# A change to a kernel

A Trainium2 kernel in raw Bass. Each change is traced through the code before it is run; then its result is given, and at the end why.

## The inputs

From the reference program:

~~~python
kernel_name = 'mk_seq_postln_d2_jaxref_r8_d6b08e'
~~~

The reference program's inputs, by name, type and shape:

~~~text
L0_attn_embedding: float32 [4, 1024, 128]
L0_attn_Wq: float32 [128, 128]
L0_attn_bq: float32 [128]
L0_attn_Wk: float32 [128, 128]
L0_attn_bk: float32 [128]
L0_attn_Wv: float32 [128, 128]
L0_attn_bv: float32 [128]
L0_attn_Wo: float32 [128, 128]
L0_attn_bo: float32 [128]
L0_ffn_wqkv: float32 [2, 128, 1536]
L0_ffn_q_scale: float32 [2, 64]
L0_ffn_k_scale: float32 [2, 64]
L0_ffn_wo: float32 [2, 512, 128]
L0_ffn_ln_g: float32 [2, 128]
L0_ffn_ln_b: float32 [2, 128]
L0_ffn_w1: float32 [2, 128, 682]
L0_ffn_b1: float32 [2, 682]
L0_ffn_w2: float32 [2, 341, 128]
L0_ffn_b2: float32 [2, 128]
L1_attn_ln_w: float32 [128]
L1_attn_ln_b: float32 [128]
L1_attn_w_q: float32 [128, 128]
L1_attn_w_kv: float32 [128, 256]
L1_attn_w_o: float32 [128, 128]
L1_attn_theta: float32 []
L1_ffn_w_gate: int32 [384, 128]
L1_ffn_w_up: int32 [384, 128]
L1_ffn_w_down: int32 [128, 384]
~~~

## The kernel

This version passes the check below. Parts that the changes do not touch are left out, as marked.

~~~python
from contextlib import ExitStack
import numpy as np
import concourse.bass as bass
from concourse import mybir
ACT = mybir.ActivationFunctionType
ALU = mybir.AluOpType
AX = mybir.AxisListType
F32 = mybir.dt.float32
BF16 = mybir.dt.bfloat16
I32 = mybir.dt.int32
P = 128
B = 4
S = 1024
# ... lines 14 to 16 left out
CH = 512
CT = CH // P
# ... lines 19 to 24 left out
WH = 8
WD = 64
INNER = WH * WD
WINDOW = 64
KEYS = WINDOW + P
PAIRS = WH // 2
HALF = WH // 2
HIDDEN = 341
# ... lines 33 to 41 left out
    def __init__(self, eng, sem, per, i, passed=None):
        self.eng, self.sem, self.per, self.i, self.n, self.passed = eng, sem, per, i, 0, passed
# ... lines 44 to 53 left out
class Scope:
# ... lines 55 to 57 left out
    def sb(self, name, shape, dt=F32):
        return self.ctx.enter_context(self.nc.sbuf_tensor(f"{self.tag}_{name}", shape, dt))
    def ps(self, name, shape, dt=F32):
        return self.ctx.enter_context(self.nc.psum_tensor(f"{self.tag}_{name}", shape, dt))
    def sem(self, name):
        handle = self.nc.alloc_semaphore(name=f"{self.tag}_{name}")
        if not self.handles:
            self.signals.callback(self.clear)
        self.handles.append(handle)
        return handle
# ... lines 68 to 71 left out
    def sems(self, name, n=2):
        return [self.sem(f"{name}{k}") for k in range(n)]
# ... lines 74 to 76 left out
class Landing:
    def __init__(self, s, name, per):
        self.sems, self.count = s.sems(name), 16 * per
    def all(self, eng):
        for sem in self.sems:
            eng.wait_ge(sem, self.count)
class Kept:
    LOADS = 8 + 2 * (5 + 14) + 5 + 3
    def __init__(self, nc, ctx, early):
# ... lines 86 to 91 stand in the diff
        self.gain, self.bias = s.sb("gain", [P, 1]), s.sb("bias", [P, 1])
        self.raw = s.sb("raw", [P, 3, 3 * P], I32)
        self.cast = s.sb("cast", [P, 3, 3 * P])
        self.angles_in, self.tables_ready, self.trig_ready, self.rope_ready = (
# ... lines 96 to 101 left out
        self.pos = s.sb("pos", [P, S // P])
        self.basef = s.sb("basef", [P, HD // 2])
        self.hi16 = s.sb("hi16", [P, 1], BF16)
        self.ang = s.sb("ang", [P, 4, S // P, HD // 2])
        self.trig = s.sb("trig", [P, 2, S // P, HD // 2])
        self.rt = s.sb("rt", [P, 4, S // P, HD])
        self.rope = s.sb("rope", [P, 2, S])
# ... lines 109 to 116 left out
        self.mixer_in = {"N": s.sb("N", [P, 2, CT, D]), "HT": s.sb("HT", [P, 2, CH]), "mhalf": s.sb("mhalf", [P, CT]),
                         "stats": s.sb("stats", [P, CT, 6]), "mv": s.sb("mv", [P, 2, 2, CT, 2])}
        self.mixer_in.update({n: s.sb(n, [P, 2, 2, CT]) for n in ("veps", "rstd", "shift")})
# ... lines 120 to 123 left out
        self.wo0 = s.sb("wo0", [P, D])
        self.bo0 = s.sb("bo0", [P, D])
        self.local = [{"wqkv": s.sb(f"wqkv{n}", [P, 3 * INNER]), "wo": s.sb(f"lwo{n}", [P, PAIRS, D]),
                       "scales": s.sb(f"scales{n}", [P, 2, WD]), "tab": s.sb(f"tab{n}", [P, 4, S // P, WD])} for n in range(2)]
# ... lines 128 to 133 stand in the diff
        def bring(dst, src):
            eng.dma_start(dst, src).then_inc(self.arrived, 16)
        if share == 0:
            bring(self.wo0[:, :], a["L0_attn_Wo"])
# ... lines 138 to 172 left out
    def prepare_tables(self, pool, layer):
        pool.wait_ge(self.arrived, 16 * self.LOADS)
        nc, half_d, k = self.nc, WD // 2, self.local[layer]
        for z in range(2):
            cos, sin = k["tab"][:, 2 * z, :, :], k["tab"][:, 2 * z + 1, :, :]
            g = k["scales"][:, z, :].rearrange("p (a d) -> p a d", a=1)
            nc.gpsimd.tensor_tensor(cos, cos, g.broadcast_to([P, S // P, WD]), ALU.mult).then_inc(self.ready, 1)
# ... lines 180 to 245 left out
    def spread_rows(self, pool):
        pool.wait_ge(self.rope_ready, 8)
        for z in range(2):
            one = self.rt[:, z].rearrange("p t (a d) -> p t a d", a=1)
            self.nc.gpsimd.tensor_copy(self.rows[:, z], one.broadcast_to([P, S // P, H, HD])).then_inc(self.spread, 1)
# ... lines 251 to 338 left out
        last = nc.vector.bn_stats(stats[:, t, :], x[:, t, :])
# ... lines 340 to 342 left out
        last = nc.vector.bn_aggr(mv[:, t, :], stats[:, t, :])
    st.then_wait(last)
    return nc.vector.tensor_scalar(veps[:, :], mv[:, :, 1], EPS, None, ALU.add)
def phase_l0_project(nc, s, kept, a, x, wq, bq, wk, bk, wv, bv, q_parts, k_parts, v_all, zero_rows, zeros_d, operands):
    CHUNKS = T // CH
    BATCHES = B - 1
    Q, K, V = operands
    SCALE = float(HD) ** -0.5
    with s.ctx:
        ident, bvr = kept.ident, kept.mixer_in["N"][:, 0, 0, :]
        w = {n: s.sb("w" + n, [P, D]) for n in "qkv"}
        bias = {n: s.sb("b" + n, [P, 1]) for n in "qk"}
        bqs = s.sb("bqs", [P, 1])
        X = s.sb("X", [P, 2, CT, D])
        XT = s.sb("XT", [P, 2, CH])
# ... lines 358 to 365 stand in the diff
        cleared = s.sem("cleared")
        first_in, batch_in = s.sem("first_in"), s.sem("batch_in")
        x_in = s.sems("x_in")
        x_turned = s.sem("x_turned")
        xt_ready = s.sem("xt_ready")
        made = {n: s.sem("made" + n) for n in "qkv"}
        taken = {n: s.sem("taken" + n) for n in "qkv"}
        split = {n: s.sem("split" + n) for n in "qk"}
        stored = {n: s.sems("stored" + n) for n in "qk"}
        dve_step = s.sem("dve_step")
        with nc.Block() as block:
            RUNS = [(0, 3), (3, 2), (5, 1)]
            def keys_of(eng, b, signal, cols=slice(0, S)):
                for part, (band, n) in enumerate(RUNS):
                    first = GROUP_ROWS * (b // GB) + band * HD
                    of_head = k_parts[part:part + 1, 0:HD, b * S + cols.start:b * S + cols.stop]
# ... lines 382 to 402 left out
            def _(sp):
# ... lines 404 to 439 left out
                sp.wait_ge(batch_in, 16 * (2 * len(RUNS) * B - 2 * len(RUNS)))
                sp.wait_ge(zeroed, 16 * len(zero_rows))
            @block.tensor
            def _(pe):
# ... lines 444 to 450 left out
                def project(c):
                    pe.wait_ge(xt_ready, c + 1)
                    for n in "qk":
                        if c > 1:
                            pe.wait_ge(taken[n], c - 1)
                        nc.tensor.matmul(pM[n][c % 2][:, :], w[n][:, :], XT[:, c % 2, :], start=True, stop=True).then_inc(made[n], 1)
# ... lines 457 to 463 left out
                    last.then_inc(made["v"], 1)
# ... lines 465 to 473 left out
            def _(act):
# ... lines 475 to 478 left out
                def take_turned(c):
                    act.wait_ge(x_turned, c + 1)
                    if c > 1:
                        act.wait_ge(made["v"], c - 1)
                    nc.scalar.copy(XT[:, c % 2, :], pT[c % 2][:, :]).then_inc(xt_ready, 1)
# ... lines 484 to 488 left out
                for c in range(CHUNKS):
                    j = c % 2
                    for n, b, scale in (("q", bqs, SCALE), ("k", bias["k"], 1.0)):
                        act.wait_ge(made[n], c + 1)
# ... lines 493 to 498 left out
                    act.wait_ge(made["v"], c + 1)
# ... lines 500 to 540 left out
class ProjectTail:
# ... lines 542 to 544 left out
    def __init__(self, nc, s, kept, attn, x_in_d, x_out_d, landing, following, pX, pS):
        self.nc, self.kept, self.attn, self.landing, self.following = nc, kept, attn, landing, following
# ... lines 547 to 549 left out
        self.room, self.AT = kept.mixer_in, kept.mixer_in["HT"]
        self.pX, self.pY = pX, [None] * self.HALF + [pS[y // 2][:, y % 2, :] for y in range(4)]
        self.x_in = s.sems("x_in", len(self.ORDER))
        (self.half_set, self.turned, self.at_ready, self.made, self.biased, self.added, self.var_ready, self.rstd_ready,
         self.shift_ready, self.normed, self.stats_step, self.stats_passed) = (
            s.sem(n) for n in "half_set turned at_ready made biased added var_ready rstd_ready shift_ready z_normed stats_step stats_passed".split())
    def banks(self, slot):
        for i in range(self.HALF):
            self.pY[i] = self.pX[slot][:, :]
        return [self.pX[(slot + 1) % 3], self.pX[(slot + 2) % 3]]
# ... lines 560 to 562 left out
    def store(self, sp):
        for i, c in enumerate(self.ORDER):
            if i == 2:
                sp.wait_ge(self.landing.sems[0], 16)
                self.following.load(sp)
            sp.wait_ge(self.normed, i + 1)
            sp.dma_start(self.out_rows[c // 2, c % 2], self.chunks[:, c]).then_inc(self.landing.sems[i % 2], 16)
    def gpsimd(self, pool):
        r = self.room
        nc = self.nc
        nc.gpsimd.memset(r["mhalf"][:, :], -0.5).then_inc(self.half_set, 1)
# ... lines 574 to 578 left out
        for i in range(len(self.ORDER)):
# ... lines 580 to 583 left out
            nc.gpsimd.tensor_tensor(r["rstd"][:, 0, j], r["veps"][:, 0, j], r["mhalf"][:, :], ALU.pow).then_inc(self.rstd_ready, 1)
    def turn(self, pe, i, pT):
        c = self.ORDER[i]
        if i > 1:
            pe.wait_ge(self.at_ready, i - 1)
        for t in range(CT):
            last = self.nc.tensor.transpose(pT[i % 2][:, t * P:(t + 1) * P], self.attn[:, c * CT + t, :], self.kept.ident[:, :])
        last.then_inc(self.turned, 1)
    def project(self, pe, i):
        pe.wait_ge(self.at_ready, i + 1)
# ... lines 594 to 598 left out
        last.then_inc(self.made, 1)
    def take(self, eng, copy, i, pT):
        eng.wait_ge(self.turned, i + 1)
        if i > 1:
            eng.wait_ge(self.made, i - 1)
        copy(self.AT[:, i % 2, :], pT[i % 2][:, :]).then_inc(self.at_ready, 1)
# ... lines 605 to 618 left out
    def add(self, dve, i):
        r, j, x = self.room, i % 2, self.chunks[:, self.ORDER[i]]
        dve.wait_ge(self.made, i + 1)
        dve.wait_ge(self.biased, i + 1)
        self.nc.vector.tensor_tensor(x, self.pY[i].rearrange("p (t d) -> p t d", t=CT), x, ALU.add).then_inc(self.added, 1)
# ... lines 624 to 687 left out
def phase_l0_heads(nc, s, ended, kept, a, q_parts, k_parts, v_all, attn, operands, x_out_d, landing, following):
    UNITS = 2 * H
    NT = S // P
    HQ = S // 2
# ... lines 692 to 694 left out
    RING = 3
# ... lines 696 to 701 left out
    with s.ctx:
        ident = kept.ident
        Q, K, V = operands
        E = [s.sb(f"E{j}", [P, B, HQ]) for j in range(SLOTS)]
# ... lines 706 to 709 left out
        negp = [s.sb(f"negp{j}", [MAX_ROWS * ROWS, P], BF16) for j in range(2)]
        O = s.sb("O", [P, HQ])
        OS = s.sb("OS", [P, HQ])
        inv = s.sb("inv", [P, QT, B])
# ... lines 714 to 722 stand in the diff
        exped = s.sems("exped")
        summed = s.sems("summed", SLOTS)
        crossed = s.sem("crossed")
        topped = s.sem("topped")
        folded = s.sems("folded")
        neg_turned = s.sems("neg_turned")
        neg_high = s.sem("neg_high")
        neg_parted = s.sems("neg_parted")
        constants = s.sem("constants")
        neg_split = s.sems("neg_split")
        neg_stored = s.sems("neg_stored")
# ... lines 734 to 752 left out
        class Banks:
            def __init__(self):
                self.at, self.last = 0, ["top"] * RING
            def take(self, kind="top"):
                slot, held = self.at % RING, self.last[-RING]
                back = RING - 1 - sum(k != "top" for k in self.last[len(self.last) - RING:])
                self.at += 1
                self.last.append(kind)
                return slot, held, back
# ... lines 762 to 767 left out
        with nc.Block() as block:
# ... lines 769 to 878 left out
            def _(pe):
                banks = Banks()
                turned = [None, None]
                def bank(kind, tops):
                    slot, held, back = banks.take(kind)
                    if held == "neg":
                        pe.wait_ge(neg_split[turned[0].z], turned[0].h + 1)
                    elif held == "out":
                        pe.wait_ge(o_taken, turned[1].n + 1)
# ... lines 888 to 977 left out
                pT = tail.banks(banks.at % RING)
# ... lines 979 to 988 left out
            def _(act):
                banks = Banks()
# ... lines 991 to 996 left out
                def take_neg(m):
# ... lines 998 to 1001 left out
                    nc.scalar.copy(negp[m.z][:, :], pX[slot][0:MAX_ROWS * ROWS, 0:P]).then_inc(neg_split[m.z], 1)
                def take_out(n):
# ... lines 1004 to 1006 left out
                    nc.scalar.copy(OS[:, :], pX[slot][:, :]).then_inc(o_taken, 1)
# ... lines 1008 to 1010 left out
                def unit(n, before, after, after2):
                    for g in range(NT):
                        act.wait_ge(summed[g % SLOTS], (NT // SLOTS) * n.n + g // SLOTS)
                        for k in range(2):
                            act.wait_ge(scored[k], NT * n.n + g + 1)
                            nc.scalar.activation(E[g % SLOTS][:, 2 * k:2 * k + 2, :], pS[k][:, :, :], ACT.Exp).then_inc(exped[k], 1)
# ... lines 1017 to 1032 left out
                pT = tail.banks(banks.at % RING)
# ... lines 1034 to 1036 left out
            def _(dve):
                banks = Banks()
                def top(m, q):
                    if q == 0:
                        dve.wait_ge(folded[m.z], m.h)
                    for k in range(2):
                        slot, _, _ = banks.take()
                        dve.wait_ge(crossed, TOPS * m.n + 2 * q + k + 1)
                        nc.vector.tensor_reduce(top2[m.z][:, ROW_ORDER[q], k:k + 1], pX[slot][:, :], AX.X, ALU.max).then_inc(topped, 1)
# ... lines 1046 to 1084 left out
class LocalStart:
    def __init__(self, nc, s, kept, x_pad):
        self.nc, self.kept, self.x_pad = nc, kept, x_pad
        tiles = kept.rows[:, :, :, :, :].rearrange("p z t h d -> p z t (h d)")
        self.Hs, self.HT, self.Y = tiles[:, 0, 0:4, :], tiles[:, 1, 0:3, :], tiles[:, 1, 4:6, :]
        self.h_in = s.sems("h_in", 4)
        self.turned, self.ht_ready = s.sem("turned"), s.sem("ht_ready")
# ... lines 1092 to 1096 left out
    def turn(self, pe, bank):
        pe.wait_ge(self.h_in[0], 32)
        self.nc.tensor.transpose(bank[:, 0:P], self.Hs[:, 0, :], self.kept.ident[:, :]).then_inc(self.turned, 1)
    def take(self, act, bank):
        act.wait_ge(self.turned, 1)
        self.nc.scalar.copy(self.HT[:, 0, :], bank[:, 0:P]).then_inc(self.ht_ready, 1)
# ... lines 1103 to 1108 left out
class FfnFeed:
    def __init__(self, nc, room, s, mids, first_rows, weights):
        self.nc, self.mids, self.first_rows, self.weights = nc, mids, first_rows, weights
        self.room = {n: room.sb(n, shape) for n, shape in (
            ("H", [P, 2, CT, D]), ("X0", [P, 2, CT, D]), ("X1", [P, 2, CT, D]), ("HT", [P, 2, CH]), ("mhalf", [P, CT]),
            ("stats", [P, CT, 6]), ("mv", [P, 2, 2, CT, 2]), ("veps", [P, 2, 2, CT]), ("rstd", [P, 2, 2, CT]))}
        self.h_in, self.x_in = s.sems("h_in_f"), s.sems("x_in_f")
        self.mhalf_set, self.in_step, self.stats_passed = s.sem("mhalf_set_f"), s.sem("in_step"), s.sem("stats_passed")
        self.var_in, self.rstd_in, self.h_normed, self.turned, self.ht_ready = (
            s.sem(n) for n in ("var_in", "rstd_in", "h_normed", "turned_f", "ht_ready_f"))
    CHUNKS = T // CH
# ... lines 1120 to 1128 left out
    def load_h(self, sp, n):
        layer, nn = n // self.CHUNKS, n % self.CHUNKS
        if n >= 2:
            sp.wait_ge(self.turned, n - 1)
# ... lines 1133 to 1136 left out
    def load_x(self, sp, n):
        layer, nn = n // self.CHUNKS, n % self.CHUNKS
        for r, x in enumerate(self.residuals(layer)):
            sp.dma_start(self.room[f"X{r}"][:, n % 2], self.rows(x, nn)).then_inc(self.x_in[n % 2], 16)
    def halves(self, pool):
        self.nc.gpsimd.memset(self.room["mhalf"][:, :], -0.5).then_inc(self.mhalf_set, 1)
        pool.wait_ge(self.mhalf_set, 1)
    def power(self, pool, n):
        r = self.room
        pool.wait_ge(self.var_in, n + 1)
        self.nc.gpsimd.tensor_tensor(r["rstd"][:, 0, n % 2], r["veps"][:, 0, n % 2], r["mhalf"][:, :], ALU.pow).then_inc(self.rstd_in, 1)
# ... lines 1148 to 1171 left out
def phase_layers(nc, tensors, signals, kept, start, arrived, feed, pad, into_mixer, ended):
    NT = S // P
    RING = 4
    LAYERS = 2
    ALL = LAYERS * TILES
    CHUNKS = T // CH
    KT = -(-HIDDEN // P)
# ... lines 1179 to 1181 left out
    mhalf = s.sb("mhalf", [P, 2 * WH])
    X = s.sb("X", [P, 2, D])
    Hs, HT, Y = start.Hs, start.HT, start.Y
# ... lines 1185 to 1188 left out
    C = s.sb("C", [P, 2, 2, INNER])
    N = s.sb("N", [P, 2, 2, INNER])
    V = s.sb("V", [P, 2, INNER])
    VA = s.sb("VA", [P, 2, INNER])
    QT = s.sb("QT", [P, PAIRS, P])
    KTT = s.sb("KT", [P, PAIRS, 2, 2, WINDOW])
    nb = s.sb("nb", [P, 2, WH])
    tot, rec = (s.sb(n, [P, WH]) for n in ("tot", "rec"))
    E = s.sb("E", [P, 2, PAIRS, P])
    ET = s.sb("ET", [P, 2, PAIRS, P])
    OT = s.sb("OT", [P, PAIRS, P])
    G = [s.sb(f"G{k}", [P, CH]) for k in range(KT)]
    U = [s.sb(f"U{k}", [P, 2, CH]) for k in range(KT)]
    FY = s.sb("FY", [P, 2, CT, D])
# ... lines 1203 to 1212 stand in the diff
    s = signals
    mhalf_set = s.sem("mhalf_set")
    cleared, least_set = s.sem("cleared"), s.sem("least_set")
    h_in, turned, ht_ready = start.h_in, start.turned, start.ht_ready
    x_in, stored = s.sems("x_in"), s.sems("stored")
    v_low, v_high = s.sems("v_low"), s.sems("v_high")
    (qk_made, v_made, v_ready, squared, summed, clamped, inv_ready, spun,
     added, rotated, qk_turned, q_ready, k_ready, scored, biased, weighed, ot_ready, y_made, y_ready) = (
        s.sem(n) for n in "qk_made v_made v_ready squared summed clamped inv_ready spun "
        "added rotated qk_turned q_ready k_ready scored biased weighed ot_ready y_made y_ready".split())
    exped, inverted, scaled, e_turned, et_ready = (s.sems(n) for n in "exped inverted scaled e_turned et_ready".split())
    made, gated, hid_ready = (s.sem(n) for n in ("made", "gated", "hid_ready"))
    down_made, down_taken, var_out, rstd_out, shift_out, done = (
        s.sem(n) for n in ("down_made", "down_taken", "var_out", "rstd_out", "shift_out", "done"))
    out_step, out_passed, x_summed = (s.sem(n) for n in ("out_step", "out_passed", "x_summed"))
    x_stored = s.sems("x_stored")
# ... lines 1229 to 1238 left out
    class Chunk:
# ... lines 1240 to 1244 left out
        def pair(self, k):
# ... lines 1246 to 1258 left out
        before = [(m, j) for m in range(n, -1, -1) for j in range(KT - 1, -1, -1) if (m, j) < (n, k) and CHUNK[m].pair(j) == p]
# ... lines 1260 to 1263 left out
    def run(layer, n, *ops):
        for op, offset, *rest in ops:
            if 0 <= n + offset < TILES:
                op(Tile(TILES * layer + n + offset), *rest)
# ... lines 1268 to 1271 left out
    with nc.Block() as block:
        @block.sync
        def _(sp):
# ... lines 1275 to 1305 left out
            def store_x(n):
                sp.wait_ge(down_taken, n + 1)
                sp.dma_start(feed.rows(pad["l0"][:, 1:1 + S, :], n), token_rows[:, n]).then_inc(x_stored[n % 2], 16)
# ... lines 1309 to 1349 left out
        def _(pe):
            def turn(t):
                if t.k == 0:
                    return
                pe.wait_ge(h_in[t.ring], 32 * (t.per(RING) + 1))
                reach(pe, ht_ready, t.k)
                if t.kk == 0:
                    n, k = [(m, j) for m in range(CHUNKS) for j in range(KT) if CHUNK[m].pair(j) == 2][-1]
                    pe.wait_ge(hid_ready, KT * n + k + 1)
                    dst = pQK[:, 0, 0:P]
                elif t.kk < 3:
                    if t.layer:
                        pe.wait_ge(feed.ht_ready, CHUNKS * t.layer)
# ... lines 1363 to 1368 left out
                nc.tensor.transpose(dst, Hs[:, t.ring, :], ident[:, :]).then_inc(turned, 1)
            def qk(t):
                pe.wait_ge(ht_ready, t.k + 1)
# ... lines 1372 to 1375 left out
            def v(t):
                reach(pe, v_ready, t.k)
                if t.kk == 0:
                    pe.wait_ge(ht_ready, t.k + 3)
                nc.tensor.matmul(pV[:, :], HT[:, t.turn, :], t.wqkv[:, 2 * INNER:3 * INNER], start=True, stop=True).then_inc(v_made, 1)
# ... lines 1381 to 1458 left out
                nc.tensor.matmul(banks[p][0][0:rows, :], m.wg[:, k * P:k * P + rows], feed.room["HT"][:, m.u, :], start=True, stop=True)
                nc.tensor.matmul(banks[p][1][0:rows, :], m.wu[:, k * P:k * P + rows], feed.room["HT"][:, m.u, :], start=True, stop=True)\
# ... lines 1461 to 1636 left out
        def _(pool):
# ... lines 1638 to 1652 left out
            def root(t):
                pool.wait_ge(clamped, t.k + 1)
                reach(pool, rotated, t.k)
                nc.gpsimd.tensor_tensor(inv[:, :], ss[:, :], mhalf[:, :], ALU.pow).then_inc(inv_ready, 1)
# ... lines 1657 to 1663 left out
            def power_out(n):
# ... lines 1665 to 1667 left out
                nc.gpsimd.tensor_tensor(rstd[:, m.u], veps[:, m.u], feed.room["mhalf"][:, :], ALU.pow).then_inc(rstd_out, 1)
# ... lines 1669 to 1696 left out
        def _(dve):
# ... lines 1698 to 1719 left out
            def take_v(t):
# ... lines 1721 to 1724 left out
                nc.vector.tensor_copy(V[:, t.u, :], pV[:, :]).then_inc(v_ready, 1)
# ... lines 1726 to 1739 left out
            def add_x(t):
# ... lines 1741 to 1743 left out
                nc.vector.tensor_tensor(Y[:, t.u, :], pO[:, 0, :], X[:, t.u, :], ALU.add).then_inc(y_ready, 1)
            def feed_take(n):
                m = CHUNK[n]
                dve.wait_ge(feed.turned, n + 1)
                reach(dve, made, KT * (n - 1))
                nc.vector.tensor_scalar(feed.room["HT"][:, m.u, :], m.turned_in(), m.own[:, 2 * KT:2 * KT + 1], m.own[:, 2 * KT + 1:2 * KT + 2],
                                        ALU.mult, ALU.add).then_inc(feed.ht_ready, 1)
            def hidden(n, k):
                m, rows = CHUNK[n], width[k]
                dve.wait_ge(gated, KT * n + k + 1)
                reach(dve, down_made, n - 1)
                nc.vector.scalar_tensor_tensor(U[k][0:rows, m.u, :], banks[m.pair(k)][1][0:rows, :], m.own[0:rows, KT + k:KT + k + 1],
                                               G[k][0:rows, :], ALU.add, ALU.mult).then_inc(hid_ready, 1)
            def add_rows(n):
# ... lines 1758 to 1763 left out
                nc.vector.tensor_tensor(dst, pY.rearrange("p (t d) -> p t d", t=CT), feed.room["X0"][:, m.u], ALU.add).then_inc(down_taken, 1)
# ... lines 1765 to 1806 left out
            def forward(layer):
# ... lines 1808 to 1838 left out
                if following:
                    run(layer + 1, -1, (spin, 2, 0))
# ... lines 1841 to 1844 left out
                if following:
                    run(layer + 1, -1, (spin, 2, 1), (sum_squares, 2), (take_v, 1), (clamp, 2))
# ... lines 1847 to 1852 left out
                forward(layer)
class IntStart:
    def __init__(self, nc, s, sems, kept, hidden):
        self.nc, self.kept, self.hidden, self.KT = nc, kept, hidden, hidden // P
# ... lines 1857 to 1872 stand in the diff
        if n > 0:
            pe.wait_ge(self.ht_ready, n)
        for t in range(CT):
            last = self.nc.tensor.transpose(bank[:, t * P:(t + 1) * P], self.rows[:, n, t, :], ident[:, :])
        last.then_inc(self.turned, 1)
    def take(self, dve, bank, n=0):
        dve.wait_ge(self.turned, n + 1)
        self.nc.vector.tensor_copy(self.room["HT"][:, n % 2, :], bank).then_inc(self.ht_ready, 1)
def phase_ffn(nc, s, start, ended, kept, weights, c, gate, hidden, ln, norm_out, by_act, x_out_d=None, arrived=None, landing=None, following=None):
    KT = -(-hidden // P)
    width = [min(P, hidden - k * P) for k in range(KT)]
    CHUNKS = T // CH
    with s.ctx:
        ident = kept.ident
        wg, wu, wd = (weights[n] for n in ("wg", "wu", "wd"))
        own = start.own if ln else None
        HT = start.room["HT"]
        token_rows = kept.token_rows[:, :, :].rearrange("p (c t) d -> p c t d", t=CT)
        G = [s.sb(f"G{k}", [P, CH]) for k in range(KT)]
        U = [s.sb(f"U{k}", [P, 2, CH]) for k in range(KT)]
        Y = s.sb("Y", [P, 2, CT, D])
        halves = s.sb("halves", [P, CT])
# ... lines 1895 to 1906 stand in the diff
        stored = landing.sems if landing else None
        y_free = y_taken if norm_out else done
        TERMS = []
        if ln:
            TERMS = [lambda u, r=r: start.room[f"X{r}"][:, u] for r in range(1, len(start.residuals))]
            TERMS.append(lambda u: start.b2r[:, :].rearrange("p (t d) -> p t d", t=1).broadcast_to([P, CT, D]))
        def residual(n):
            return start.room["X0"][:, n % 2] if ln else token_rows[:, n]
        with nc.Block() as block:
# ... lines 1916 to 1946 left out
            def _(pool):
                nc.gpsimd.memset(halves[:, :], -0.5).then_inc(halves_set, 1)
                pool.wait_ge(halves_set, 1)
                def step(n):
# ... lines 1951 to 1957 left out
                    if ln and live(n):
                        pool.wait_ge(start.x_in[u], 16 * len(start.residuals) * (n // 2 + 1))
                        for a, term in enumerate(TERMS):
# ... lines 1961 to 1969 left out
            def _(pe):
                if not ln:
                    pe.wait_ge(start.weights_ready, 3)
                def step(n):
                    u = n % 2
# ... lines 1975 to 1980 stand in the diff
                        nc.tensor.matmul(pU[k][0:m, :], wu[:, k * P:k * P + m], HT[:, u, :], start=True, stop=True)\
                            .then_inc(made[k], 1)
                    if live(n):
                        pe.wait_ge(ht_ready, n + 1)
                        for k in range(KT - 1):
                            up(k)
                    if live(n - 1):
                        for k in range(KT):
                            reach(pe, hid_ready[k], n)
                        reach(pe, y_free, n - 1)
                        for t in range(CT):
                            for k in range(KT):
                                m = width[k]
                                last = nc.tensor.matmul(pY[:, t * P:(t + 1) * P], U[k][0:m, 1 - u, t * P:(t + 1) * P], wd[0:m, k, :],
                                                        start=(k == 0), stop=(k == KT - 1))
# ... lines 1996 to 2003 left out
            def _(act):
                def gate_of(n, k):
                    act.wait_ge(made[k], n + 1)
# ... lines 2007 to 2009 left out
                    nc.scalar.activation(G[k][0:m, :], pG[k][0:m, :], gate, bias=bias, scale=c).then_inc(gated[k], 1)
# ... lines 2011 to 2031 left out
            def _(dve):
                def step(n):
                    u, o, v = n % 2, n - 1, 1 - n % 2
                    def hidden_features(k):
                        m = width[k]
                        dve.wait_ge(gated[k], n + 1)
                        reach(dve, y_made, n - 1)
                        nc.vector.scalar_tensor_tensor(U[k][0:m, u, :], pU[k][0:m, :], own[0:m, KT + k:KT + k + 1] if ln else c,
                                                       G[k][0:m, :], ALU.add if ln else ALU.mult, ALU.mult).then_inc(hid_ready[k], 1)
# ... lines 2041 to 2080 left out
class MixerStart:
    def __init__(self, nc, s, kept):
        self.nc, self.kept, self.room = nc, kept, kept.mixer_in
        self.rows = kept.token_rows[:, :, :].rearrange("p (c t) d -> p c t d", t=CT)
        self.halves_set, self.in_step, self.stats_passed = s.sem("halves_set"), s.sem("in_step"), s.sem("stats_passed")
        self.var_in, self.rstd_in, self.shift_in, self.h_normed, self.turned, self.ht_ready = (
            s.sem(n) for n in ("var_in", "rstd_in", "shift_in", "h_normed", "turned", "ht_ready"))
    def power(self, pool, c):
        r = self.room
        if c == 0:
            self.nc.gpsimd.memset(r["mhalf"][:, :], -0.5).then_inc(self.halves_set, 1)
# ... lines 2092 to 2095 left out
        self.nc.gpsimd.tensor_tensor(r["rstd"][:, 0, c % 2], r["veps"][:, 0, c % 2], r["mhalf"][:, :], ALU.pow).then_inc(self.rstd_in, 1)
# ... lines 2097 to 2109 left out
    def norm(self, act, c):
        r, u = self.room, c % 2
        if c > 1:
            act.wait_ge(self.turned, c - 1)
# ... lines 2114 to 2118 left out
    def turn(self, pe, bank, c=0):
        pe.wait_ge(self.h_normed, c + 1)
        if c > 0:
            pe.wait_ge(self.ht_ready, c)
        for t in range(CT):
            last = self.nc.tensor.transpose(bank[:, t * P:(t + 1) * P], self.room["N"][:, c % 2, t, :], self.kept.ident[:, :])
        last.then_inc(self.turned, 1)
    def take(self, act, bank, c=0):
        act.wait_ge(self.turned, c + 1)
        self.nc.scalar.activation(self.room["HT"][:, c % 2, :], bank[:, :], ACT.Identity, bias=self.kept.bias[:, :], scale=self.kept.gain[:, :])            .then_inc(self.ht_ready, 1)
# ... lines 2129 to 2140 left out
def phase_l1_attention(nc, s, kept, start, following, ended):
# ... lines 2142 to 2145 left out
    CHUNKS = 2 * B
    UP = [0, 4, 2, 6, 1, 5, 3, 7]
    with s.ctx:
        ident, wqkv, wo = kept.ident, kept.wqkv, kept.wo
        X, room = start.rows, start.room
        HT, mhalf, stats, mv, veps, rstd, shift = (room[n] for n in ("HT", "mhalf", "stats", "mv", "veps", "rstd", "shift"))
# ... lines 2152 to 2157 left out
        ZC = s.sb("ZC", [P, 2 * P])
        Z2 = s.sb("Z2", [P, PH, VW])
        OT = s.sb("OT", [P, 2, CH])
        rec = s.sb("rec", [P, 2, CT, PH])
# ... lines 2162 to 2172 stand in the diff
        kv_made, v_taken, k_spun, k_added, fk_ready = (s.sem(n) for n in ("kv_made", "v_taken", "k_spun", "k_added", "fk_ready"))
        z_made, zt_ready, z_turned, zc_ready, z_mixed, z_ready = (
            s.sem(n) for n in ("z_made", "zt_ready", "z_turned", "zc_ready", "z_mixed", "z_ready"))
        o_made, o_turned, rec_ready, a_ready, a_turned, at_ready, y_made, y_taken = (
            s.sem(n) for n in ("o_made", "o_turned", "rec_ready", "a_ready", "a_turned", "at_ready", "y_made", "y_taken"))
        ot_ready = s.sems("ot_ready")
# ... lines 2179 to 2187 left out
        def run(b, *ops):
            for op, j, offset, *rest in ops:
                if 0 <= b + offset < B:
                    op(Chunk(b + offset, j), *rest)
        with nc.Block() as block:
            @block.gpsimd
            def _(pool):
# ... lines 2195 to 2204 left out
                def power_out(m):
                    reach(pool, done, m.c - 1)
                    pool.wait_ge(var_out, m.c + 1)
                    nc.gpsimd.tensor_tensor(rstd[:, 1, m.u], veps[:, 1, m.u], mhalf[:, :], ALU.pow).then_inc(rstd_out, 1)
# ... lines 2209 to 2240 left out
            def _(pe):
# ... lines 2242 to 2245 left out
                def make_q(m):
                    pe.wait_ge(ht_ready, m.c + 1)
# ... lines 2248 to 2253 left out
                def make_kv(m):
                    pe.wait_ge(ht_ready, m.c + 1)
# ... lines 2256 to 2262 left out
                def form(m, n):
# ... lines 2264 to 2268 left out
                    nc.tensor.matmul(pF[n % 2][:, :], kept.forms[rows, quarter % 2, par, :], QR[rows, m.u, :], start=True, stop=True).then_inc(formed, 1)
# ... lines 2270 to 2289 left out
                def mix_z(m):
                    pe.wait_ge(zc_ready, m.b + 1)
                    nc.tensor.matmul(pZ[:, 0:2 * P], kept.mixer[:, :], ZC[:, :], start=True, stop=True).then_inc(z_mixed, 1)
# ... lines 2293 to 2316 left out
                def project(m):
                    pe.wait_ge(at_ready, m.c + 1)
                    for t in range(CT):
                        last = nc.tensor.matmul(pT[:, t * P:(t + 1) * P], AT[:, m.u, t * P:(t + 1) * P], wo[:, :], start=True, stop=True)
                    last.then_inc(y_made, 1)
                def step(b):
                    run(b, (turn_h, 0, 1), (make_q, 0, 1), (make_kv, 0, 1), (turn_h, 1, 1), (read_out, 0, 0, 0), (form, 0, 1, 0),
# ... lines 2324 to 2329 left out
                for b in range(-1, B):
                    step(b)
                pe.wait_ge(ft_ready, PH * CHUNKS)
                pe.wait_ge(k_spun, CHUNKS)
                following.turn_weights(pe, (pF[0], pF[1], pK))
# ... lines 2335 to 2340 stand in the diff
                    start.norm(act, m.c)
                def norm_out(m):
                    act.wait_ge(shift_out, m.c + 1)
                    for t in range(CT):
                        last = nc.scalar.activation(X[:, m.c, t, :], Y[:, m.u, t, :], ACT.Identity, bias=shift[:, 1, m.u, t:t + 1],
                                                    scale=rstd[:, 1, m.u, t:t + 1])
                    last.then_inc(done, 1)
                def take_h(m):
                    reach(act, kv_made, m.c - 1)
                    reach(act, q_made, m.c - 1)
                    if m.c > 0:
                        start.take(act, pT, m.c)
                def take_v(m):
# ... lines 2354 to 2358 left out
                    nc.scalar.copy(v, pV[:, :].rearrange("p (n r d) -> p n r d", r=2, d=HD)).then_inc(v_taken, 1)
                def take_form(m, n):
# ... lines 2361 to 2363 left out
                    nc.scalar.activation(FT[:, m.u, UP[n], :], pF[n % 2][:, :], ACT.Square, bias=kept.mixed[:, 20:21]).then_inc(ft_ready, 1)
                def take_z(m):
                    act.wait_ge(z_made, 2 * (m.b + 1))
                    reach(act, z_turned, m.b)
                    nc.scalar.copy(ZT[:, :, 0:2 * FORMS], pZ[:, 0:4 * FORMS].rearrange("p (g f) -> p g f", g=2)).then_inc(zt_ready, 1)
                def take_zt(m):
                    act.wait_ge(z_turned, m.b + 1)
                    reach(act, z_mixed, m.b)
                    nc.scalar.copy(ZC[:, :], pZ[:, 2 * P:4 * P]).then_inc(zc_ready, 1)
                def take_out(m, g):
                    act.wait_ge(o_made, 2 * m.c + g + 1)
                    reach(act, o_turned, 2 * (m.c - 1) + g + 1)
                    nc.scalar.copy(OT[:, g, :], pM[0][:, :]).then_inc(ot_ready[g], 1)
                def take_a(m):
                    act.wait_ge(a_turned, m.c + 1)
                    reach(act, y_made, m.c - 1)
                    nc.scalar.copy(AT[:, m.u, :], pT[:, :]).then_inc(at_ready, 1)
                def step(b):
                    run(b, (take_h, 0, 1), (take_out, 0, 0, 0), (take_v, 0, 1), (take_h, 1, 1), (take_out, 0, 0, 1), (take_form, 0, 1, 0),
                        (take_form, 0, 1, 1), (take_form, 0, 1, 2), (take_form, 0, 1, 3), (take_form, 0, 1, 4), (take_form, 0, 1, 5),
# ... lines 2384 to 2390 stand in the diff
            def _(dve):
                def stats_in(m):
                    start.take_stats(dve, m.c)
                def stats_out(m):
# ... lines 2395 to 2399 left out
                def spin_q(m):
# ... lines 2401 to 2403 left out
                    nc.vector.tensor_tensor(CQ[:, m.u], pM[0][:, :], kept.rope[:, 0, cols], ALU.mult)
                    nc.vector.tensor_tensor(SQ[:, m.u], pM[1][:, :], kept.rope[:, 1, cols], ALU.mult).then_inc(q_spun, 1)
# ... lines 2406 to 2416 left out
                def take_mixed(m):
# ... lines 2418 to 2425 left out
                def divide(m, g):
# ... lines 2427 to 2436 left out
                def add_x(m):
                    dve.wait_ge(y_made, m.c + 1)
                    reach(dve, done, m.c - 1)
                    nc.vector.tensor_tensor(Y[:, m.u], pT[:, :].rearrange("p (t d) -> p t d", t=CT), X[:, m.c], ALU.add).then_inc(y_taken, 1)
                def shift_in_by(m):
                    start.shift_by(dve, m.c)
                def shift_out_by(m):
                    dve.wait_ge(rstd_out, m.c + 1)
                    reach(dve, done, m.c - 1)
                    nc.vector.scalar_tensor_tensor(shift[:, 1, m.u], mv[:, 1, m.u, :, 0], -1.0, rstd[:, 1, m.u], ALU.mult, ALU.mult)\
                        .then_inc(shift_out, 1)
# ... lines 2448 to 2459 stand in the diff
    q_parts = scratch("q_parts", [3, P, T], BF16)
    k_parts = scratch("k_parts", [3, P, T], BF16)
    pad = {n: scratch(n, [B, 1 + S, D]) for n in ("xa", "m0", "l0", "m1")}
    tokens = {n: v[:, 1:1 + S, :] for n, v in pad.items()}
    with ExitStack() as ctx:
        early = ctx.enter_context(ExitStack())
        kept = Kept(nc, ctx, early)
# ... lines 2467 to 2486 left out
        with ExitStack() as rooms:
            room = Scope(nc, rooms, "w")
# ... lines 2489 to 2541 left out
~~~

## The check

Each version is built for the chip and then run in the instruction-level simulator with its race detector on. The run must end, and the outputs must be finite and agree with the reference within bounds. A version can fail by a data race, a semaphore race, a deadlock, NaN or inf, wrong values, a read of memory that it has not written, or a refusal by the build. The simulator fills memory that was never written with NaN and refuses most reads of bytes that still belong to an earlier tile.

## Change 1, to the kernel above

~~~diff
--- before.py
+++ after.py
@@ -86,6 +86,7 @@
         s = Scope(nc, ctx, "kept")
         self.nc = nc
         self.ident_in, self.arrived, self.ready = s.sem("ident_in"), s.sem("arrived"), s.sem("ready")
+        self.psum = [s.ps(f"pair{n}", [P, 2, CH]) for n in range(4)]
         self.ident = s.sb("ident", [P, P])
         self.wqkv = s.sb("wqkv", [P, 3 * D])
         self.wo = s.sb("wo", [P, D])
@@ -128,6 +129,8 @@
         self.ffn = [{"wg": s.sb(f"wg{n}", [P, HIDDEN]), "wu": s.sb(f"wu{n}", [P, HIDDEN]), "wd": s.sb(f"wd{n}", [P, 3, D]),
                      "own": s.sb(f"own{n}", [P, 8]), "b2r": s.sb(f"b2r{n}", [P, D])} for n in range(2)]
         self.rows = s.sb("rows", [P, 2, S // P, H, HD])
+    def banks(self):
+        return [pair[:, z, :] for pair in self.psum for z in range(2)]
     def load_ident(self, eng, a):
         eng.dma_start(self.ident[:, :], a["ident"]).then_inc(self.ident_in, 16)
     def load(self, eng, a, share):
@@ -358,8 +361,9 @@
         F = {n: s.sb("f" + n, [P, 2, CH]) for n in "qk"}
         R = s.sb("R", [P, CH])
         PT = {n: s.sb("pt" + n, [P, 2, 3, CH], BF16) for n in "qk"}
-        pT = [s.ps(f"pT{j}", [P, CH]) for j in range(2)]
-        pM = {n: [s.ps(f"p{n}{j}", [P, CH]) for j in range(2)] for n in "qkv"}
+        banks = kept.banks()
+        pT = banks[0:2]
+        pM = {n: banks[2 + 2 * k:4 + 2 * k] for k, n in enumerate("qkv")}
         qk_in, v_in = s.sem("qk_in"), s.sem("v_in")
         zeroed = s.sem("zeroed")
         bias_scaled = s.sem("bias_scaled")
@@ -714,9 +718,9 @@
         last_inv = s.sb("last_inv", [P, QT, B])
         ones = s.sb("ones", [P, 1])
         minus = s.sb("minus", [P, 1])
-        pS = [s.ps(f"pS{j}", [P, 2, HQ]) for j in range(2)]
-        pX = [s.ps(f"pX{j}", [P, S // 2]) for j in range(RING)]
-        pO = s.ps("pO", [P, HQ])
+        pS = [kept.psum[j][:, :, :] for j in range(2)]
+        pX = kept.banks()[4:4 + RING]
+        pO = kept.banks()[7]
         loaded = s.sems("loaded", R)
         v_ready = s.sems("v_ready", R)
         scored = s.sems("scored")
@@ -1203,10 +1207,10 @@
     stats = s.sb("stats", [P, CT, 6])
     mv = s.sb("mv", [P, 2, CT, 2])
     veps, rstd, shift = (s.sb(n, [P, 2, CT]) for n in ("veps", "rstd", "shift"))
-    pS = [s.ps(f"pS{u}", [P, 2, PAIRS, P]) for u in range(2)]
-    pQK = s.ps("pQK", [P, 2, INNER])
-    pV = s.ps("pV", [P, INNER])
-    pO = s.ps("pO", [P, PAIRS, P])
+    pS = [kept.psum[u][:, :, :].rearrange("p z (a c) -> p z a c", a=PAIRS) for u in range(2)]
+    pQK = kept.psum[2][:, :, :]
+    pV = kept.banks()[6]
+    pO = kept.banks()[7].rearrange("p (a c) -> p a c", a=PAIRS)
     banks = [[pS[u][:, z, :, :].rearrange("p a c -> p (a c)") for z in range(2)] for u in range(2)] + [[pQK[:, z, :] for z in range(2)]]
     pY = pO[:, :, :].rearrange("p a c -> p (a c)")
     token_rows = kept.token_rows[:, :, :].rearrange("p (c t) d -> p c t d", t=CT)
@@ -1857,16 +1861,27 @@
         self.weights = {"wg": s.sb("wg", [P, hidden]), "wu": s.sb("wu", [P, hidden]), "wd": s.sb("wd", [P, self.KT, D])}
         self.room = {"HT": s.sb("HT", [P, 2, CH])}
         self.rows = kept.token_rows[:, :, :].rearrange("p (c t) d -> p c t d", t=CT)
-        self.weights_turned, self.weights_ready, self.turned, self.ht_ready = (
-            sems.sem(n) for n in ("weights_turned", "weights_ready", "turned", "ht_ready"))
+        self.weights_turned, self.weights_ready, self.turned, self.ht_ready, self.made, self.silu_set = (
+            sems.sem(n) for n in ("weights_turned", "weights_ready", "turned", "ht_ready", "made_first", "silu_set"))
+        self.silu = s.sb("silu", [P, CT])
+    def load_silu(self, act):
+        self.nc.scalar.activation(self.silu[:, :], self.kept.mixer_in["mhalf"][:, :], ACT.Silu).then_inc(self.silu_set, 1)
+    def first_products(self, pe, banks):
+        pe.wait_ge(self.ht_ready, 1)
+        for z, w in enumerate((self.weights["wg"], self.weights["wu"])):
+            pe.wait_ge(self.weights_ready, z + 1)
+            last = self.nc.tensor.matmul(banks[z][:, :], w[:, 0:P], self.room["HT"][:, 0, :], start=True, stop=True)
+        last.then_inc(self.made, 1)
     def turn_weights(self, pe, banks):
         for z in range(3):
             for t in range(self.KT):
                 last = self.nc.tensor.transpose(banks[z][:, t * P:(t + 1) * P], self.kept.cast[:, z, t * P:(t + 1) * P], self.kept.ident[:, :])
             last.then_inc(self.weights_turned, 1)
-    def take_weights(self, dve, banks):
+    def take_weights(self, dve, banks, which):
         w = self.weights
         for z, dst in enumerate((w["wg"][:, :], w["wu"][:, :], w["wd"][:, :, :].rearrange("p t d -> p (t d)"))):
+            if z not in which:
+                continue
             dve.wait_ge(self.weights_turned, z + 1)
             self.nc.vector.tensor_copy(dst, banks[z][:, 0:self.hidden]).then_inc(self.weights_ready, 1)
     def turn(self, pe, bank, ident, n=0):
@@ -1895,12 +1910,11 @@
         stats = s.sb("stats", [P, CT, 6])
         mv = s.sb("mv", [P, 2, CT, 2])
         veps, rstd, shift = (s.sb(n, [P, 2, CT]) for n in ("veps", "rstd", "shift"))
-        pT = s.ps("pT", [P, CH])
-        pG = [s.ps(f"pG{k}", [P, CH]) for k in range(KT)]
-        pU = [s.ps(f"pU{k}", [P, CH]) for k in range(KT)]
-        pY = s.ps("pY", [P, CH])
+        banks = kept.banks()
+        pT, pG, pU, pY = banks[0], banks[1:1 + KT], banks[4:4 + KT], banks[7]
         turned, ht_ready = start.turned, start.ht_ready
-        made, gated, hid_ready = (s.sems(n, KT) for n in ("made", "gated", "hid_ready"))
+        made = [start.made, *s.sems("made", KT - 1)]
+        gated, hid_ready = (s.sems(n, KT) for n in ("gated", "hid_ready"))
         y_made, y_taken, var_out, rstd_out, shift_out, done = (
             s.sem(n) for n in ("y_made", "y_taken", "var_out", "rstd_out", "shift_out", "done"))
         out_step, out_passed, x_summed, halves_set = (s.sem(n) for n in ("out_step", "out_passed", "x_summed", "halves_set"))
@@ -1975,6 +1989,8 @@
                     if live(n + 1):
                         start.turn(pe, pT, ident, n + 1)
                     def up(k):
+                        if n == 0 and k == 0:
+                            return
                         reach(pe, hid_ready[k], n)
                         m = width[k]
                         nc.tensor.matmul(pG[k][0:m, :], wg[:, k * P:k * P + m], HT[:, u, :], start=True, stop=True)
@@ -2162,11 +2178,8 @@
         A = s.sb("A", [P, 2, CT, D])
         AT = s.sb("AT", [P, 2, CH])
         Y = s.sb("Y", [P, 2, CT, D])
-        pT = s.ps("pT", [P, CH])
-        pM = [s.ps(f"pM{z}", [P, CH]) for z in range(2)]
-        pK, pV = s.ps("pK", [P, CH]), s.ps("pV", [P, CH])
-        pF = [s.ps(f"pF{z}", [P, CH]) for z in range(2)]
-        pZ = s.ps("pZ", [P, CH])
+        banks = kept.banks()
+        pT, pM, pK, pV, pF, pZ = banks[0], banks[1:3], banks[3], banks[4], banks[5:7], banks[7]
         set_up = s.sem("set_up")
         ht_ready = start.ht_ready
         q_made, q_spun, q_ready, formed, ft_ready = (s.sem(n) for n in ("q_made", "q_spun", "q_ready", "formed", "ft_ready"))
@@ -2335,6 +2348,8 @@
                 pe.wait_ge(v_taken, CHUNKS)
                 pe.wait_ge(done, 1)
                 following.turn(pe, pV, ident)
+                pe.wait_ge(at_ready, CHUNKS)
+                following.first_products(pe, (pM[0], pV))
             @block.scalar
             def _(act):
                 def norm_in(m):
@@ -2384,7 +2399,10 @@
                         (take_out, 1, 0, 0), (take_form, 0, 1, 6), (take_form, 0, 1, 7), (take_a, 0, 0), (take_form, 1, 1, 0),
                         (take_form, 1, 1, 1), (take_out, 1, 0, 1), (take_form, 1, 1, 2), (take_form, 1, 1, 3), (norm_in, 0, 2),
                         (take_form, 1, 1, 4), (take_v, 1, 1), (take_a, 1, 0), (norm_in, 1, 2), (take_form, 1, 1, 5),
-                        (take_form, 1, 1, 6), (norm_out, 0, 0), (take_z, 0, 1), (take_form, 1, 1, 7), (take_zt, 0, 1), (norm_out, 1, 0))
+                        (take_form, 1, 1, 6), (norm_out, 0, 0), (take_z, 0, 1), (take_form, 1, 1, 7), (take_zt, 0, 1))
+                    if b + 1 == B:
+                        following.load_silu(act)
+                    run(b, (norm_out, 1, 0))
                 for b in range(-1, B):
                     step(b)
             @block.vector
@@ -2448,12 +2466,14 @@
                 def step(b):
                     run(b, (stats_in, 0, 2), (spin_q, 0, 1), (spin_k, 0, 1), (stats_in, 1, 2), (divide, 0, 0, 0), (divide, 0, 0, 1),
                         (shift_in_by, 0, 2), (spin_q, 1, 1), (spin_k, 1, 1), (divide, 1, 0, 0), (add_x, 0, 0), (shift_in_by, 1, 2),
-                        (divide, 1, 0, 1), (stats_out, 0, 0), (add_x, 1, 0), (shift_out_by, 0, 0), (stats_out, 1, 0),
-                        (shift_out_by, 1, 0), (take_mixed, 0, 1))
+                        (divide, 1, 0, 1), (stats_out, 0, 0), (add_x, 1, 0), (shift_out_by, 0, 0), (stats_out, 1, 0))
+                    if b + 1 == B:
+                        following.take(dve, pV[:, :])
+                        following.take_weights(dve, (pF[0], pF[1], pK), range(1))
+                    run(b, (shift_out_by, 1, 0), (take_mixed, 0, 1))
                 for b in range(-1, B):
                     step(b)
-                following.take_weights(dve, (pF[0], pF[1], pK))
-                following.take(dve, pV[:, :])
+                following.take_weights(dve, (pF[0], pF[1], pK), range(1, 3))
 def build(nc, a, out):
     def scratch(name, shape, dt=F32):
         return nc.dram_tensor(name, shape, dt, kind="Internal").ap()
~~~

### Trace

1. The hunks in order.
   - `Kept` gains `self.psum`, four `[P, 2, CH]` F32 tensors, and `banks()`, eight `[P, CH]` views.
   - `phase_l0_project`: `pT` and `pM` become views 0..7.
   - `phase_l0_heads`: `pS` = pairs 0 and 1, `pX` = views 4, 5, 6, `pO` = view 7.
   - `phase_layers`: `pS` = pairs 0 and 1, `pQK` = pair 2, `pV` = view 6, `pO` = view 7.
   - `IntStart`: semaphores `made_first` and `silu_set`, buffer `silu`, methods `load_silu` and `first_products`, argument `which`.
   - `phase_ffn`: views, `made[0] = start.made`, and `up(0)` skipped at n == 0.
   - `phase_l1_attention`: views, `first_products` at the PE tail, `load_silu` before the last `norm_out`, and `take` and part 0 of `take_weights` moved into the last DVE step.

2. PSUM space. One pair is 2 * 512 * 4 = 4096 bytes, two banks; four pairs are 16 KiB, all eight banks. Any remaining `s.ps` would not fit. Every `s.ps` printed is replaced: project 2 + 6 = 8, heads 4 + 3 + 1 = 8, layers 4 + 2 + 1 + 1 = 8, ffn 1 + 3 + 3 + 1 = 8, attention 1 + 2 + 1 + 1 + 2 + 1 = 8. Each phase already used eight banks, so no further allocation could have lived beside them. Space closes.

3. Shapes. `banks()` gives `[P, 512]` APs. `pX[slot][:, :]`, `pT[c % 2][:, :]` and `pQK[:, z, :]` slice an AP. `pS` in layers is rearranged with a = PAIRS = 4 and c = 128, and INNER is 512 = CH. `self.pX[slot]` in `ProjectTail` and `pS[y // 2][:, y % 2, :]` are valid on `[P, 2, 512]`. In ffn, `hidden` must give KT = 3 for `banks[1:4]` and `banks[4:7]`; `kept.raw` holds 3 * P columns, so `hidden` is 384 there. Shapes close.

4. Do the same bank numbers meet across phases? Formerly each phase's tensors lay in order over the same eight banks, so physical reuse between phases already existed. Layout per phase is unchanged: project pT 0-1, q 2-3, k 4-5, v 6-7; attention pT 0, pM 1-2, pK 3, pV 4, pF 5-6, pZ 7; ffn pT 0, pG 1-3, pU 4-6, pY 7. Each phase ends with its `nc.Block()`, as before. What does cross from attention to ffn is new: `first_products` writes pM[0] = view 1 and pV = view 4, and ffn reads pG[0] = view 1 and pU[0] = view 4. The numbers agree.

5. Who writes the operands of `first_products`? It waits `self.ht_ready` >= 1, then `weights_ready` >= 1 for wg and >= 2 for wu. `HT[:, 0, :]` comes from `take`: `tensor_copy(self.room["HT"][:, n % 2, :], bank)` on pV. `pV` is read there and then overwritten by the wu product. The wait ht_ready >= 1 precedes that write on PE, so the read of pV has ended.

6. Do readers of pM[0] = view 1 end before the wg product? It is written by make_q and by the read-out, whose readers are `spin_q` on DVE and `take_out`: `nc.scalar.copy(OT[:, g, :], pM[0][:, :]).then_inc(ot_ready[g], 1)`. After it, PE may also turn the result into some bank for `divide`. The added wait is `at_ready` >= CHUNKS = 8. The last take_a (chunk 7) waits `a_turned` 8, whose transposes read A from the last `divide`. `divide` reads either pM[0] or pM[1] after the turns; `at_ready` 8 implies all divides ended, and ACT order puts take_out(7, 1) before take_a(7). pM[0] is free, with ACT completion carried by the ot_ready chain through PE.

7. Circular wait? DVE in the last step, b = 3: ... `stats_out(6)`, `add_x(7)`, `shift_out_by(6)`, `stats_out(7)`, then `following.take`, `take_weights` part 0, then `shift_out_by(7)`. `take` waits start's `turned` >= 1. PE issues `following.turn` after `ft_ready` 64, `k_spun` 8, `turn_weights`, `v_taken` 8, `done` 1. `done` 1 comes from ACT `norm_out(0)`, long past. PE's last step ends with `project(7)`, whose at_ready 8 needs only ACT's take_a. The DVE's earlier `add_x(7)` needs y_made 8, which PE gives before the tail. So PE reaches `turn` and DVE passes. Then `first_products` needs weights_ready 2, which DVE gives after `shift_out_by(7)`, waiting `rstd_out` 8 from Pool. Pool's power_out(7) needs `var_out` 8, from stats_out(7), already issued, and `done` 6, by `reach(pool, done, m.c - 1)`. `done` 6 is norm_out(5) on ACT in step 2. No wait returns to PE. The cycle question closes.

8. What does `following.turn` read? `self.rows[:, n, t, :]` with n = 0, the token rows of chunk 0, written by `norm_out(0)`; `done` >= 1 covers it.

9. Which banks do the weights use? `turn_weights` puts them in pF[0], pF[1], pK. Formerly the tail copies came after everything. Now z = 0 is copied earlier and z = 1, 2 later; neither order writes to those banks again. `weights_turned` counts 1, 2, 3; `weights_ready` counts 1, 2, 3 from DVE alone. `wd` lies in pK = view 3, which becomes ffn pG[2]. The ffn's first pG[2] write follows `pe.wait_ge(start.weights_ready, 3)`, and the Block boundary. pF[0] and pF[1] = views 5 and 6 likewise. `kept.cast` is untouched.

10. Does the moved `take` break a buffer's life? HT, wg and wu live in `IntStart`'s own scope `s`, not in the attention's. Where that scope is opened is on left-out lines, but the old tail already wrote the same tiles during attention. `silu` sits beside them in `s`: 16 bytes.

11. `load_silu` reads `kept.mixer_in["mhalf"][:, :]`, `[P, CT]`, written by Pool `memset(...).then_inc(self.halves_set, 1)` in `MixerStart.power(c = 0)`. Is ACT ordered behind it? ACT `norm` waits on shift_in, which DVE forms after rstd_in, which Pool's `pow` sets after the memset and, at c == 0, lines 2092 to 2095. By the last step ACT has waited `shift_out` 7, whose chain runs through Pool's `rstd_out`, and Pool reads `mhalf` there after its own wait. Order closes transitively. Nothing rewrites `mhalf` at the end; the `ProjectTail` memset belongs to an earlier phase. The value is -0.5 and Silu(-0.5) is finite; the table load is the build's. No one waits on `silu_set`, and nobody reads `silu`.

12. Semaphore `made[0] = start.made`. PE raises it once in `first_products`; in ffn, `gate_of(0, 0)` waits `made[0]` >= 1 and passes; `up(0)` at n = 1 raises it to 2, and `gate_of(1, 0)` waits 2. Over the chunks, 1 + 7 = 8 matches. At n = 7 the wait is 8. But `phase_ffn` is also written for `ln` true: `own = start.own if ln else None`. A call with an `ln` start would need `start.made`, and printed `FfnFeed` has no `made`. That feed now serves `phase_layers`, which has its own loop, and `start.weights_ready` and `start.turn(pe, pT, ident, n + 1)` match `IntStart`'s signature. The calls to `phase_ffn` sit in lines 2489 to 2541, left out. The `LN` branches carry names such as `start.b2r` and `start.residuals` that the printed FfnFeed lacks (it has `residuals(layer)` as a method), so no printed class could be a legal `ln` start.

13. Skipping `up(0)` at n = 0 removes its `reach(pe, hid_ready[0], 0)`, which is vacuous. The last-k product `up(KT - 1)` is at other lines; KT = 3 makes k = 0 distinct. PE waits `ht_ready` 1 still. `pG[0]` rewrite at n = 1 waits `hid_ready[0]` >= 1, raised by the DVE that read pU[0] after `gated[0]`.

14. Cross-block visibility: ACT reads pG[0] in ffn after made[0] >= 1, and the increment is attached to the wu matmul; MATMULs complete in program order by the Trainium skill's TensorE page, so the wg product is landed too. The semaphores come from `sems`, the wider scope already used for `ht_ready`, which likewise carries 1 across the phases, so the clear of the attention scope does not touch it.

15. Collision in a bank: while PE writes pM[0] = view 1, does DVE or ACT touch view 1? ACT has only norm_out and `load_silu` left; DVE has shift_out, weight copies on views 5, 6, 3. pV = view 4: ACT `take_v` done by v_taken 8. PE's own transposes into pV precede. The Trainium skill's PSUM page asks for separation by bank and quadrant, and each pair here is split by a wait.

16. `take` of pV stands before `take_mixed` in step 3, but `take_mixed` with offset 1 has b + 1 = 4, outside B, so it is skipped. At step 2 the guard `b + 1 == B` is false.

17. Weighing: the riskiest new access is the wg product into pM[0] while attention is closing; `pe.wait_ge(at_ready, CHUNKS)` covers it. Next is the wu product over pV, covered by `ht_ready` 1. The unseen calls and clears leave a small doubt. The forecast is a pass.

Verdict before the run: it passes the check (chance of passing: 84 in 100).

### Result

The version passed the check. It also gave the right result on a Trainium2 chip.

## Why change 1 passed

A near version read memory that it had not written, or went out of bounds:

~~~text
RuntimeError: Attempt to read data for psum tensor f2_pG0 (id: 29) accessed memory that's potentially conflicting with
  - la_pM0 (line 61, 
~~~

From that version to this one (the hunks that bear on the fault; 3 others are left out):

~~~diff
--- before.py
+++ after.py
@@ -87,4 +87,5 @@
         self.nc = nc
         self.ident_in, self.arrived, self.ready = s.sem("ident_in"), s.sem("arrived"), s.sem("ready")
+        self.psum = [s.ps(f"pair{n}", [P, 2, CH]) for n in range(4)]
         self.ident = s.sb("ident", [P, P])
         self.wqkv = s.sb("wqkv", [P, 3 * D])
@@ -129,4 +130,6 @@
                      "own": s.sb(f"own{n}", [P, 8]), "b2r": s.sb(f"b2r{n}", [P, D])} for n in range(2)]
         self.rows = s.sb("rows", [P, 2, S // P, H, HD])
+    def banks(self):
+        return [pair[:, z, :] for pair in self.psum for z in range(2)]
     def load_ident(self, eng, a):
         eng.dma_start(self.ident[:, :], a["ident"]).then_inc(self.ident_in, 16)
@@ -1907,8 +1911,6 @@
         mv = s.sb("mv", [P, 2, CT, 2])
         veps, rstd, shift = (s.sb(n, [P, 2, CT]) for n in ("veps", "rstd", "shift"))
-        pT = s.ps("pT", [P, CH])
-        pG = [s.ps(f"pG{k}", [P, CH]) for k in range(KT)]
-        pU = [s.ps(f"pU{k}", [P, CH]) for k in range(KT)]
-        pY = s.ps("pY", [P, CH])
+        banks = kept.banks()
+        pT, pG, pU, pY = banks[0], banks[1:1 + KT], banks[4:4 + KT], banks[7]
         turned, ht_ready = start.turned, start.ht_ready
         made = [start.made, *s.sems("made", KT - 1)]
@@ -2177,9 +2179,6 @@
         AT = s.sb("AT", [P, 2, CH])
         Y = s.sb("Y", [P, 2, CT, D])
-        pT = s.ps("pT", [P, CH])
-        pM = [s.ps(f"pM{z}", [P, CH]) for z in range(2)]
-        pK, pV = s.ps("pK", [P, CH]), s.ps("pV", [P, CH])
-        pF = [s.ps(f"pF{z}", [P, CH]) for z in range(2)]
-        pZ = s.ps("pZ", [P, CH])
+        banks = kept.banks()
+        pT, pM, pK, pV, pF, pZ = banks[0], banks[1:3], banks[3], banks[4], banks[5:7], banks[7]
         set_up = s.sem("set_up")
         ht_ready = start.ht_ready
~~~

The riskiest place is the handover in PSUM. `following.first_products(pe, (pM[0], pV))` writes chunk 0's gate and up products for the first block of hidden features (k == 0) during attention, and the FFN skips `up(0)` there through `if n == 0 and k == 0`. It then reads them as `pG[0]` and `pU[0]`.

The near version gave each phase its own tensors: `pM = [s.ps(f"pM{z}", ...)]` in attention and `pG = [s.ps(f"pG{k}", ...)]` in the FFN. Its message names both: reading `f2_pG0` touched memory conflicting with `la_pM0`. The rule comes from the message and the stated check: most reads, under another tensor's name, of bytes last written as an earlier tensor are refused, even at the same place.

Here `self.psum` is allocated once in `Kept`. Attention takes `banks[1:3]` and `banks[4]`, the FFN `banks[1:1 + KT]` and `banks[4:4 + KT]`. So `pM[0]` and `pG[0]` are both view 1 of one tensor, and `pV` and `pU[0]` are both view 4.

The order also holds. `pe.wait_ge(at_ready, CHUNKS)` comes after the last `take_out` on the in-order ACT queue. `ht_ready` 1 comes after the copy out of `pV`. `made = [start.made, ...]` carries the completion into `gate_of(0, 0)`.

The trace in hindsight. The forecast was right, but the deciding point was only half seen. Step 4 found that the views match (1 with 1, 4 with 4) and closed with "The numbers agree". It never said that the tensor must be the same one, which is what the near version lacked.

Step 15 is false in "weight copies on views 5, 6, 3": the wg product first waits for `weights_ready` 1, so the copy from view 5 has ended and only views 6 and 3 remain.

Step 6 guessed which bank `divide` reads, and step 11 guessed at `norm`'s wait; both lines are left out. Steps 10, 12 and 14 rested on unseen scopes or calls. The pass settles these doubts for this build in the simulator. The separate chip run gave the right result.

To carry over. When a product made in one phase is consumed in PSUM by the next, check that both phases reach it through the same allocated tensor, not merely the same bank number, and that the wait before the early write covers the bank's last reader.
